# A change to a kernel

A Trainium2 kernel in raw Bass. Each change is traced through the code before it is run; then its result is given, and at the end why.

## The inputs

From the reference program:

~~~python
kernel_name = 'mk_conv_attn_hybrid_d2_conv_nhwc256_r2_6d79b2'
~~~

The reference program's inputs, by name, type and shape:

~~~text
x: float32 [8, 32, 32, 128]
L0_conv_W1: float32 [128, 32]
L0_conv_b1: float32 [32]
L0_conv_W2: float32 [32, 72]
L0_conv_b2: float32 [72]
L1_attn_norm1_g: float32 [128]
L1_attn_norm1_b: float32 [128]
L1_attn_Wq: float32 [128, 128]
L1_attn_Wkv: float32 [128, 128]
L1_attn_Wproj: float32 [128, 128]
L1_attn_bproj: float32 [128]
L1_attn_norm2_g: float32 [128]
L1_attn_norm2_b: float32 [128]
L1_attn_W1: float32 [512, 128]
L1_attn_b1: float32 [512]
L1_attn_W2: float32 [128, 512]
L1_attn_b2: float32 [128]
L1_ffn_router_w: float32 [8, 128]
L1_ffn_w1: float32 [8, 341, 128]
L1_ffn_w2: float32 [8, 128, 341]
L1_ffn_w3: float32 [8, 341, 128]
~~~

## The kernel

This version passes the check below. Parts that the changes do not touch are left out, as marked.

~~~python
from contextlib import ExitStack
import numpy as np
import concourse.bass as bass
from concourse import mybir
F32 = mybir.dt.float32
F32R = mybir.dt.float32r
ALU = mybir.AluOpType
ACT = mybir.ActivationFunctionType
AX = mybir.AxisListType
P = 128
BATCH, SIDE = 8, 32
PIX = SIDE * SIDE
TOK = BATCH * PIX
TILES = TOK // P
BT = PIX // P
CHUNK = 512
CT = CHUNK // P
TAPS, GROUPS, GCH = 9, 8, 16
RED = P // 4
# ... lines 20 to 25 left out
PADI = SIDE + 2
# ... lines 27 to 37 left out
C_ALL = C_END + TAPS * P
# ... lines 39 to 41 left out
def constants():
# ... lines 43 to 46 left out
    for t in range(TAPS):
        c[p, C_END + t * P + (t * P + p) // TAPS] = 1.0
# ... lines 49 to 53 left out
    for n, inside in enumerate((key >= 1, key >= 0, key < SPAN // WIN - 1)):
        c[:, C_MASK + n * SPAN:C_MASK + (n + 1) * SPAN] = np.where(near & inside, 0.0, NEG)
    c[:, C_HI] = (p < 2 * RED) | (p == 3 * RED)
    c[:, C_LO] = ((p >= 2 * RED) & (p < 3 * RED)) | (p == 3 * RED + 1)
# ... lines 58 to 61 left out
    tile, choice = np.divmod(np.arange(2 * TILES), 2)
# ... lines 63 to 65 left out
class Signal:
    def __init__(self, sem, each):
        self.sem, self.each = sem, each
    def at(self, i, n):
        return i * self.each + n
def conv_attn_moe(nc, x, w_red, b_red, w_tap, b_tap, n1g, n1b, wq, wkv, wproj, bproj,
# ... lines 72 to 75 left out
    with ExitStack() as ctx:
        def sb(name, shape, dt=F32, scope=ctx):
            return scope.enter_context(nc.sbuf_tensor(name, shape, dt))
        def ps(name, shape, scope=ctx):
            return scope.enter_context(nc.psum_tensor(name, shape, F32))
        def sem(name, scope=ctx):
# ... lines 82 to 86 left out
        res = sb("res", [P, TILES, P])
# ... lines 88 to 92 left out
        col = sb("col", [P, 12])
        N1G, N1B, N2G, N2B, BRED, BUP = 0, 1, 2, 3, 4, 5
        bproj_row = sb("bproj_row", [P, P])
        bdown_row = sb("bdown_row", [P, P])
        w_redT = sb("w_redT", [P, 3 * RED])
        w_taps = sb("w_taps", [P, TAPS * P], F32R)
# ... lines 99 to 108 left out
        banks = [ps(f"bank{n}", [P, CHUNK]) for n in range(8)]
        with ExitStack() as ph:
# ... lines 111 to 114 left out
            rawt = sb("rawt", [P, TAPS * GROUPS], scope=ph)
            hi_t = sb("hi_t", [P, TAPS * GROUPS], F32R, scope=ph)
            lo_t = sb("lo_t", [P, TAPS * GROUPS], F32, scope=ph)
# ... lines 118 to 120 left out
            high = sem("high", ph)
# ... lines 122 to 134 left out
            with nc.Block() as block:
                @block.sync
                def _(sp):
                    sp.dma_start(cst[:, :], consts[:, 0:C_END]).then_inc(loaded, 16)
                    for k, w in enumerate((wq, wkv, wproj)):
# ... lines 140 to 144 left out
                def _(act):
                    with nc.allow_non_contiguous_dma(reason="vectors with one value per partition"):
                        for n, v in ((N1G, n1g), (N1B, n1b), (N2G, n2g), (N2B, n2b)):
                            act.dma_start(col[:, n:n + 1], v.rearrange("(p a) -> p a", a=1)).then_inc(loaded, 16)
                        for k in range(3):
                            act.dma_start(col[k * RED:(k + 1) * RED, BRED:BRED + 1], b_red.rearrange("(p a) -> p a", a=1)).then_inc(loaded, 16)
                        act.dma_start(col[:, BUP:BUP + CT], b_up.rearrange("(k p) -> p k", p=P)).then_inc(loaded, 16)
                    act.dma_start(bproj_row[:, :], bproj.rearrange("(a c) -> a c", a=1).to_broadcast([P, P])).then_inc(loaded, 16)
                    act.dma_start(bdown_row[:, :], b_down.rearrange("(a c) -> a c", a=1).to_broadcast([P, P])).then_inc(loaded, 16)
                    for k in range(3):
                        act.dma_start(w_redT[:, k * RED:(k + 1) * RED], w_red).then_inc(loaded, 16)
                    act.wait_ge(cleared, 1)
                    for k in range(3):
                        act.dma_start(rawt[k * RED:(k + 1) * RED, :], w_tap).then_inc(loaded, 16)
                    for k in range(2):
                        act.dma_start(rawt[3 * RED + k:3 * RED + k + 1, :], b_tap.rearrange("(a e) -> a e", a=1)).then_inc(loaded, 16)
                    for g, (_, pieces) in enumerate(groups):
                        act.wait_ge(turned, g + 1)
                        for (rows, a, b), dst, low in pieces[:None if pieces[-1][2] is not None else -1]:
                            ins = nc.scalar.activation(dst, banks[g % 8][0:rows, a:b] if len(dst.shape) == 2 else
                                                       banks[g % 8][0:rows, a:b].rearrange("p (k c) -> p k c", c=P), ACT.Copy)
                        ins.then_inc(high, 1)
                n_loads = 1 + 3 + 3 + 4 + 3 + 1 + 2 + 3 + 3 + 2
                @block.tensor
                def _(pe):
                    pe.wait_ge(loaded, 16 * n_loads)
                    for g, (turns, pieces) in enumerate(groups):
                        if g >= 8:
                            pe.wait_ge(emptied, g - 7)
                        for src, rows, cols, at in turns:
                            ins = pe.transpose(banks[g % 8][0:cols, at:at + rows], src, ident[0:rows, 0:rows])
                        ins.then_inc(turned, 1)
                @block.vector
                def _(dve):
# ... lines 179 to 182 left out
                    dve.wait_ge(tap_step, 1)
                    dve.tensor_tensor(lo_t[:, :], rawt[:, :], hi_t[:, :].bitcast(F32), ALU.subtract).then_inc(tap_step, 1)
                    dve.wait_ge(tap_step, 2)
                    dve.tensor_scalar(lo_t[:, :], lo_t[:, :], cst[:, C_LO:C_LO + 1], None, ALU.mult).then_inc(tap_step, 1)
                    dve.wait_ge(tap_step, 3)
                    dve.scalar_tensor_tensor(rawt[:, :], hi_t[:, :].bitcast(F32), cst[:, C_HI:C_HI + 1], lo_t[:, :],
                                             ALU.mult, ALU.add).then_inc(tap_step, 1)
                    dve.wait_ge(tap_step, 4)
                    dve.tensor_copy(w_taps[:, :].rearrange("p (g c k) -> p g c k", g=GROUPS, k=TAPS),
                                    rawt[:, :].rearrange("p (g a k) -> p g a k", g=GROUPS, a=1)
                                    .to_broadcast([P, GROUPS, GCH, TAPS]))
                    for g, (_, pieces) in enumerate(groups):
                        dve.wait_ge(high, g + 1)
                        (rows, a, b), dst, low = pieces[-1]
                        src = banks[g % 8][0:rows, a:b]
                        if len(dst.shape) == 3:
                            src = src.rearrange("p (k c) -> p k c", c=P)
                        if low is not None:
                            dve.tensor_tensor(low, src, dst.bitcast(F32), ALU.subtract).then_inc(emptied, 1)
                        else:
                            dve.tensor_copy(dst, src).then_inc(emptied, 1)
        with ExitStack() as ph:
            HALF = 2
            STEPS = HALF * TAPS
# ... lines 207 to 226 stand in the diff
            gsd = sb("gsd", [P, 1], scope=ph)
            grstd = sb("grstd", [P, 1], scope=ph)
# ... lines 229 to 238 stand in the diff
                    eng.wait_ge(S[name], count)
            def images(eng, step):
                for n in (-1, 0):
                    step(n, n % 2, lambda d: 0 <= n + d)
                with eng.Fori(0, (BATCH - 2) // 2) as i:
                    for s in range(2):
# ... lines 245 to 251 stand in the diff
                    sp.dma_start(sel, consts[:, C_END:C_ALL].rearrange("p (t c) -> p t c", c=P)).then_inc(S["sel_loaded"], 16)
                    for b in range(BATCH):
                        if b >= 2:
                            sp.wait_ge(S["x_turned"], b - 1)
                            sp.wait_ge(S["x_kept"], b - 1)
                        sp.dma_start(stage[b % 2][:, :, :], x_t[:, b * BT:(b + 1) * BT, :]).then_inc(x_loaded[b % 2], 16)
# ... lines 258 to 278 stand in the diff
                            for j in range(CT):
                                ins = pe.transpose(backb[:, j * P:(j + 1) * P], conv_cm[h][:, j * P:(j + 1) * P], ident)
                            ins.then_inc(S["conv_turned"], 1)
                        def turn():
                            pe.wait_ge(x_loaded[1 - s], (n + s) * 8 + 16)
                            w(pe, "redu_ready", HALF * (n + 1))
                            for h in range(HALF):
                                for j in range(CT):
                                    ins = pe.transpose(xcm[h][:, j * P:(j + 1) * P], stage[1 - s][:, h * CT + j, :], ident)
                            ins.then_inc(S["x_turned"], 1)
                        def average(of, value, result):
                            w(pe, of, n + 2)
                            pe.matmul(misc[:, 0:1], cst[:, C_GN:C_GN + P], value[:, :], start=True, stop=True).then_inc(S[result], 1)
                        def reduce(h):
                            w(pe, "normed", HALF * (n + 2))
# ... lines 294 to 319 stand in the diff
                    act.preload_act_table(ACT.Sqrt)
                    def step(n, s, has):
                        def keep_x():
                            act.wait_ge(x_loaded[1 - s], (n + s) * 8 + 16)
                            act.activation(tok[:, bass.ds((n + 1) * BT, BT), :], stage[1 - s][:, :, :], ACT.Copy).then_inc(S["x_kept"], 1)
                        def deviation():
                            w(act, "gsd_set", n + 2)
                            act.activation(gsd[:, :], gvar[:, :], ACT.Sqrt, bias=eps5[:, 0:1]).then_inc(S["gsd"], 1)
                        def normalise(h):
                            w(act, "gvec", n + 2)
                            act.activation(norm[1 - s][:, 1 + 16 * h:17 + 16 * h, 1:1 + SIDE],
                                           xcm[h][:, :].rearrange("p (h w) -> p h w", w=SIDE), ACT.Identity,
# ... lines 332 to 366 stand in the diff
                    for s in range(2):
                        dve.memset(norm[s][:, :, :], 0.0)
                        for h in range(HALF):
# ... lines 370 to 377 stand in the diff
                        def linked(k):
                            w(dve, "chain", CHAIN * (n + 1) + k)
                        def stats():
                            w(dve, "x_turned", n + 2)
                            for h in range(HALF):
                                ins = dve.bn_stats(bnst[:, h, :], xcm[h][:, :])
                            link(ins)
                        def channel_means():
                            linked(1)
                            dve.tensor_reduce(cstat[:, :], bnst[:, :, 1::3], AX.XY, ALU.add).then_inc(S["cmean"], 1)
                        def group_mean():
                            w(dve, "gmean", n + 2)
# ... lines 390 to 405 stand in the diff
                        def scale():
                            w(dve, "gsd", n + 2)
                            w(dve, "normed", HALF * (n + 1))
# ... lines 409 to 420 stand in the diff
                            dve.tensor_tensor(tiles, backb[:, :].rearrange("p (j c) -> p j c", c=P), tiles, ALU.add).then_inc(S["t0"], 1)
                        def t0_stats(n, h, j):
# ... lines 423 to 455 stand in the diff
                    images(dve, step)
                    dve.drain()
        def norm_scales(first, tag):
            with ExitStack() as ph:
                sd = sb("sd" + tag, [P, TILES], scope=ph)
                v2 = sb("v2" + tag, [P, TILES], scope=ph)
                step, rooted = sem("step" + tag, ph), sem("rooted" + tag, ph)
                mean = sb("mean" + tag, [P, TILES], scope=ph)
                var = sb("var" + tag, [P, TILES], scope=ph)
                half = sb("half" + tag, [P, TILES], scope=ph)
                folded = sem("folded" + tag, ph)
                with nc.Block() as block:
                    @block.scalar
                    def _(act):
                        act.wait_ge(folded, 7)
                        nc.scalar.activation(sd[:, :], var[:, :], ACT.Sqrt, bias=eps5[:, 0:1]).then_inc(rooted, 1)
                        if first:
                            act.wait_ge(step, 4)
                            nc.scalar.activation(sd[:, :], v2[:, :], ACT.Sqrt, bias=eps5[:, 0:1]).then_inc(rooted, 1)
                    @block.vector
                    def _(dve):
                        me, mo = bst[:, :, 1], bst[:, :, 4]
                        fold = [
                            lambda: dve.tensor_tensor(mean[:, :], me, mo, ALU.add),
                            lambda: dve.tensor_tensor(half[:, :], me, mo, ALU.subtract),
                            lambda: dve.tensor_tensor(var[:, :], bst[:, :, 2], bst[:, :, 5], ALU.add),
                            lambda: dve.tensor_scalar(mean[:, :], mean[:, :], 0.5, None, ALU.mult),
                            lambda: dve.scalar_tensor_tensor(half[:, :], half[:, :], 0.25, half[:, :], ALU.mult, ALU.mult),
                            lambda: dve.tensor_scalar(var[:, :], var[:, :], 1.0 / P, None, ALU.mult),
                            lambda: dve.tensor_tensor(var[:, :], var[:, :], half[:, :], ALU.add),
                        ]
                        for n, part in enumerate(fold):
# ... lines 488 to 492 left out
                        dve.scalar_tensor_tensor(sc_b[:, :], mean[:, :], -1.0, sc_a[:, :], ALU.mult, ALU.mult).then_inc(step, 1)
                        if first:
                            dve.tensor_tensor(v2[:, :], var[:, :], sc_a[:, :], ALU.mult).then_inc(step, 1)
                            dve.wait_ge(step, 3)
                            dve.tensor_tensor(v2[:, :], v2[:, :], sc_a[:, :], ALU.mult).then_inc(step, 1)
# ... lines 498 to 500 left out
                            dve.tensor_tensor(sc_c[:, :], sc_c[:, :], sc_a[:, :], ALU.mult).then_inc(step, 1)
                            dve.wait_ge(step, 6)
                            dve.scalar_tensor_tensor(sc_d[:, :], mean[:, :], -1.0, sc_c[:, :], ALU.mult, ALU.mult).then_inc(step, 1)
        norm_scales(True, "_1")
        with ExitStack() as ph:
            ht = [sb(f"ht{s}", [P, BT, P], scope=ph) for s in range(2)]
            hcm = sb("hcm", [P, PIX + 2 * WIN], scope=ph)
# ... lines 508 to 510 left out
            qcm = sb("qcm", [P, PIX], scope=ph)
            ek = sb("ek", [P, PIX], scope=ph)
            ekt = sb("ekt", [P, BT, P], scope=ph)
            q0 = sb("q0", [HD, PIX], scope=ph)
            k0 = sb("k0", [HD, PIX + 2 * WIN], scope=ph)
# ... lines 516 to 521 left out
            acm = res[:, (BATCH - 1) * BT:BATCH * BT, :].rearrange("p j c -> p (j c)")
# ... lines 523 to 541 left out
            S = {name: sem("a_" + name, ph) for name in
                 ("done0", "done1", "act_read0", "act_read1", "dve_read0", "dve_read1", "bordered",
                  "ht_ready", "kv_ready", "kmax_ready", "u_raw", "u_ready", "u_kept", "q_exp", "qs_ready",
                  "s_shift", "s_exp", "s_ready", "stats", "link0", "link1")}
            def w(eng, name, count):
                if not isinstance(count, int) or count > 0:
                    eng.wait_ge(S[name], count)
            def images(eng, step):
                for n in (-2, -1, 0):
                    step(n, n % 2, lambda d: 0 <= n + d)
                with eng.Fori(0, (BATCH - 4) // 2) as i:
# ... lines 553 to 556 left out
            def bank(s, name):
                return banks[(s * len(ORDER) + [k for _, k in ORDER].index(name)) % 8]
            def done(eng, part, image, name):
                w(eng, f"done{part}", len(JOBS[part]) * image + JOBS[part].index(name) + 1)
            def was_read(eng, part, image, name):
                who, order = ("act_read", BY_ACT[part]) if name in BY_ACT[part] else ("dve_read", BY_DVE[part])
                w(eng, f"{who}{part}", len(order) * image + order.index(name) + 1)
            with nc.Block() as block:
                @block.tensor
                def _(pe):
                    def step(n, s, has):
# ... lines 568 to 579 left out
                        def keys(name, c):
                            a = WIN + c * CHUNK
                            return pe.matmul(bank(s, name)[:, :], wkeyT[:, :], hcm[:, a:a + CHUNK], start=True, stop=True)
                        def first_keys(name, c):
                            a = WIN + c * CHUNK
                            return pe.matmul(bank(s, name)[0:HD, :], wqkvT[:, P:P + HD], hcm[:, a:a + CHUNK], start=True, stop=True)
# ... lines 586 to 620 left out
                        def attend(name, c):
                            pe.matmul(bank(s, name)[:, :], ctxs[:, :], qcm[:, c * CHUNK:(c + 1) * CHUNK],
                                      start=True, stop=False, skip_group_check=True)
                            for t in range(CT):
                                j = c * CT + t
                                o = bank(s, name)[0:HD, t * P:(t + 1) * P]
                                pe.matmul(o, va[s][:, j, :], pta[:, j, :], start=False, stop=False, skip_group_check=True)
                                ins = pe.matmul(o, vb[s][:, j, :], ptb[:, j, :], start=False, stop=True, skip_group_check=True)
# ... lines 629 to 671 left out
                def _(act):
                    act.preload_act_table(ACT.Exp)
                    act.wait_ge(S["bordered"], 1)
                    def step(n, s, has):
# ... lines 676 to 678 left out
                        def residual(tiles):
                            w(act, "stats", n)
                            w(act, "u_kept", n)
                            for j in tiles:
                                t = next_ * BT + j
                                ins = act.activation(u[1 - s][:, j, :], tok[:, bass.ds(t, 1), :].rearrange("p a c -> p (a c)"),
                                                     ACT.Identity, bias=sc_b[:, bass.ds(t, 1)], scale=sc_a[:, bass.ds(t, 1)])
                            ins.then_inc(S["u_raw"], 1)
                        def h_out(c):
                            done(act, 0, next_, f"HT{c}")
                            read(0, act.activation(hcm[:, WIN + c * CHUNK:WIN + (c + 1) * CHUNK], bank(s, f"HT{c}")[:, :],
                                                   ACT.Identity, bias=col[:, N1B:N1B + 1], scale=col[:, N1G:N1G + 1]))
                        def kv_out(m):
                            done(act, 0, next_, f"QKV{m}")
                            act.activation(kvt[:, 2 * m:2 * m + 2, :],
                                           bank(s, f"QKV{m}")[:, :].rearrange("p (h c) -> p h c", h=2)[:, :, P:2 * P],
                                           ACT.Copy).then_inc(S["kv_ready"], 1)
                        def key_out(c):
                            w(act, "kmax_ready", next_ + 1)
                            b = bank(s, f"KEY{c}")
                            act.activation(q0[:, c * CHUNK:(c + 1) * CHUNK], b[0:HD, :], ACT.Copy)
                            read(0, act.activation(ek[:, c * CHUNK:(c + 1) * CHUNK], b[:, :], ACT.Exp,
                                                   bias=nkmax[:, 0:1], accum_out=ksum[:, c:c + 1]))
                        def first_key_out(c):
                            done(act, 0, next_, f"K0{c}")
                            read(0, act.activation(k0[:, WIN + c * CHUNK:WIN + (c + 1) * CHUNK], bank(s, f"K0{c}")[0:HD, :], ACT.Copy))
                        def value_out():
                            done(act, 0, next_, "V")
                            vv = bank(s, "V")[:, 0:BT * 2 * HD].rearrange("p (j k e) -> p j k e", j=BT, k=2)
                            act.activation(va[1 - s][:, :, :], vv[:, :, 0, :], ACT.Copy)
                            read(0, act.activation(vb[1 - s][:, :, :], vv[0:SPAN - P, :, 1, :], ACT.Copy))
# ... lines 710 to 712 left out
                        def k_turned(c):
                            done(act, 1, n, f"EKT{c}")
                            read(1, act.activation(ekt[:, c * CT:(c + 1) * CT, :],
                                                   bank(s, f"EKT{c}")[:, :].rearrange("p (j c) -> p j c", c=P), ACT.Copy))
# ... lines 717 to 734 left out
                        def keep():
                            was_read(act, 1, n - 1, "Y1")
                            act.activation(res[:, bass.ds((n - 1) * BT, BT), :], u[1 - s][:, :, :], ACT.Copy).then_inc(S["u_kept"], 1)
# ... lines 738 to 774 left out
                def _(pool):
# ... lines 776 to 783 left out
                def _(dve):
# ... lines 785 to 787 left out
                    dve.sem_inc(S["bordered"], 1)
                    def step(n, s, has):
                        next_ = n + 1
                        count = [0, 0]
                        def link(part, ins):
                            ins.then_inc(S[f"link{part}"], 1)
                            count[part] += 1
                            w(dve, f"link{part}", LINKS[part] * (n + 1 - part) + count[part])
                        def read(part, ins):
                            ins.then_inc(S[f"dve_read{part}"], 1)
                        def norm(c):
# ... lines 799 to 810 left out
                        def k_max():
# ... lines 812 to 815 left out
                            dve.tensor_reduce(nkmax[:, :], kmax[:, :], AX.X, ALU.max, negate=True).then_inc(S["kmax_ready"], 1)
                        def q_out(m):
# ... lines 818 to 822 left out
                            dve.tensor_tensor(q4, q4, r.rearrange("p (h g a) -> p h g a", h=2, a=1).to_broadcast([P, 2, HEADS, HD]),
                                              ALU.mult).then_inc(S["qs_ready"], 1)
# ... lines 825 to 829 left out
                        def scores_in(m):
# ... lines 831 to 840 left out
                            dve.tensor_reduce(nmax[:, 2 * m:2 * m + 2], sm[m % 2][:, :, :], AX.X, ALU.max, negate=True).then_inc(S["s_shift"], 1)
# ... lines 842 to 856 left out
                        def stats():
# ... lines 858 to 860 left out
                            ins.then_inc(S["stats"], 1)
# ... lines 862 to 903 left out
        with ExitStack() as ph:
# ... lines 905 to 915 left out
            def w(eng, name, count):
                if not isinstance(count, int) or count > 0:
                    eng.wait_ge(S[name], count)
# ... lines 919 to 927 left out
            with nc.Block() as block:
                @block.sync
                def _(sp):
                    sp.wait_ge(padded, 1)
                    for e in range(EXPERTS):
                        for raw, w_ in ((raw1, w1), (raw3, w3)):
                            sp.dma_start(raw[:, e, 0:2, :], w_[e, 0:2 * P, :].rearrange("(k p) c -> p k c", p=P)).then_inc(w_loaded, 16)
                            sp.dma_start(raw[0:HT[2][1], e, 2, :], w_[e, 2 * P:HID, :]).then_inc(w_loaded, 16)
                @block.tensor
                def _(pe):
# ... lines 938 to 962 left out
                def _(act):
                    act.preload_act_table(ACT.Gelu)
                    def step(n, s, has):
                        if has(2):
                            w(act, "ht_turned", n + 3)
                            w(act, "h_low", n + 1)
                            act.activation(hv[s][:, :], turnb[s][:, :], ACT.Identity, bias=col[:, N2B:N2B + 1],
                                           scale=col[:, N2G:N2G + 1]).then_inc(S["h_full"], 1)
                        for k in range(UPS):
                            if has(1):
# ... lines 973 to 975 left out
                                act.activation(gv[1 - s][:, k, :], upb[k][:, :], ACT.Gelu,
                                               bias=col[:, BUP + k:BUP + k + 1]).then_inc(S["gelu"], 1)
# ... lines 978 to 983 left out
                def _(pool):
# ... lines 985 to 995 left out
                def _(dve):
                    def step(n, s, has):
# ... lines 998 to 1007 left out
                        if has(-1):
# ... lines 1009 to 1011 left out
                            ins.then_inc(S["stats"], 1)
                        if has(2):
                            w(dve, "h_high", n + 3)
                            dve.tensor_tensor(hl[s][:, :], hv[s][:, :], hh[s][:, :].bitcast(F32), ALU.subtract).then_inc(S["h_low"], 1)
# ... lines 1016 to 1032 left out
        with ExitStack() as ph:
            NB = 4
# ... lines 1035 to 1060 left out
            at = (NB + 2) * CT
# ... lines 1062 to 1074 left out
            def w(eng, name, i, n):
                eng.wait_ge(S[name].sem, S[name].at(i, n))
# ... lines 1077 to 1079 left out
            with nc.Block() as block:
                @block.sync
                def _(sp):
# ... lines 1083 to 1086 left out
                    for s in range(NB):
                        sp.wait_ge(kept[s], 16 * (TOK // CHUNK // NB))
                @block.tensor
                def _(pe):
# ... lines 1091 to 1125 left out
                    with pe.Fori(0, 2 * TILES // RING) as i:
                        for r in range(RING):
# ... lines 1128 to 1130 left out
                            pe.matmul(banks[6][:, 0:COLS], is_lo[r][:, :], is_hi[r][:, :], start=False, stop=True,
                                      skip_group_check=True).then_inc(S["hot_used"].sem, 1)
                @block.scalar
                def _(act):
                    act.preload_act_table(ACT.Exp)
                    with act.Fori(0, TOK // CHUNK // NB) as i:
                        for s in range(NB):
                            w(act, "turned", i, s + 1)
                            act.activation(hc[s % 2], banks[s % 2][:, :], ACT.Copy).then_inc(S["hc_ready"].sem, 1)
                    act.wait_ge(to_exp, 1)
                    act.activation(prob[:, :, :], prob[:, :, :], ACT.Exp).then_inc(expd, 1)
                    for g, (_, dst, low) in enumerate(groups):
                        act.wait_ge(w_turned, g + 1)
                        b = banks[g % W_BANKS]
                        if low is not None:
# ... lines 1146 to 1148 left out
                            act.activation(dst, b[:, 0:HIDP], ACT.Copy).then_inc(w_out, 1)
                        else:
                            tail = HT[-1][1]
                            act.activation(dst[:, 0:2, :], b[:, 0:2 * P].rearrange("p (k c) -> p k c", c=P), ACT.Copy)
                            act.activation(dst[0:tail, 2, :], b[0:tail, 2 * P:3 * P], ACT.Copy).then_inc(w_out, 1)
                    lo = slot[:, :, :].rearrange("p t k -> p (t k)")
                    with act.Fori(0, 2 * TILES // RING) as i:
                        for r in range(0, RING, 2):
                            w(act, "hot_used", i, r + 1)
                            act.activation(is_lo[r][:, :], cst[:, C_COL:C_COL + P], ACT.Square, bias=lo[:, bass.ds(i * RING + r, 1)],
                                           scale=-1.0).then_inc(S["squared"].sem, 1)
                        for r in range(0, RING, 2):
                            w(act, "squared", i, r // 2 + 1)
                            act.activation(is_lo[r][:, :], is_lo[r][:, :], ACT.Relu, bias=cst[:, C_ONES:C_ONES + 1],
                                           scale=-1.0).then_inc(S["hot_lo"].sem, 1)
                @block.gpsimd
                def _(pool):
                    for g, (_, dst, low) in enumerate(groups):
                        if low is not None:
                            pool.wait_ge(w_out, g + 1)
                            pool.tensor_tensor(low, whole_w[g % W_BANKS], dst.bitcast(F32), ALU.subtract).then_inc(w_low, 1)
                @block.vector
                def _(dve):
# ... lines 1172 to 1197 left out
                    dve.tensor_tensor(prob[:, :, :], prob[:, :, :], each(rmax[:, :]), ALU.subtract).then_inc(to_exp, 1)
# ... lines 1199 to 1263 left out
                    with dve.Fori(0, 2 * TILES // RING) as i:
                        for r in range(RING):
# ... lines 1266 to 1269 left out
                            dve.tensor_scalar(is_hi[r][:, :], cst[:, C_COL:C_COL + COLS], hi[:, bass.ds(q, 1)], cst[:, bass.ds(C_NAME + q, 1)],
                                              ALU.is_equal, ALU.mult).then_inc(S["hot"].sem, 1)
                    dve.wait_ge(S["hot_used"].sem, S["hot_used"].at(2 * TILES // RING, RING))
# ... lines 1273 to 1280 left out
        with ExitStack() as ph:
# ... lines 1282 to 1300 left out
            def w(eng, name, n):
                eng.wait_ge(S[name].sem, n + 1)
            with nc.Block() as block:
                @block.gpsimd
                def _(pool):
# ... lines 1306 to 1341 left out
                def _(pe):
# ... lines 1343 to 1392 left out
                def _(act):
                    def split_x(n, r):
                        w(act, "x_turned", n)
                        act.activation(xh[r % 2][:, :], xb[:, 0:P], ACT.Copy).then_inc(S["x_high"].sem, 1)
# ... lines 1397 to 1406 left out
                    with act.Fori(0, SLOTS // R) as i:
                        for s in range(R):
# ... lines 1409 to 1415 left out
                            act.activation(yt[s][:, :], yb[s % 2][:, 0:P], ACT.Copy).then_inc(S["y_ready"].sem, 1)
                @block.vector
                def _(dve):
                    def split_x(n, r):
                        w(dve, "x_high", n)
                        dve.tensor_tensor(xl[r % 2][:, :], xb[:, 0:P], xh[r % 2][:, :].bitcast(F32), ALU.subtract).then_inc(S["x_low"].sem, 1)
                    def gate_h(n, r):
                        w(dve, "silu", n)
                        w(dve, "h3", n)
                        dve.tensor_tensor(hm[r % 2][:, :], h3b[r % 2][:, 0:HIDP], sl[r % 2][:, :], ALU.mult).then_inc(S["h_ready"].sem, 1)
# ... lines 1426 to 1449 left out
        with ExitStack() as ph:
# ... lines 1451 to 1456 left out
            with nc.Block() as block:
                @block.sync
                def _(sp):
# ... lines 1460 to 1466 left out
                def _(act):
# ... lines 1468 to 1483 left out
                def _(dve):
# ... lines 1485 to 1493 left out
                def _(pool):
# ... lines 1495 to 1519 left out
~~~

## The check

Each version is built for the chip and then run in the instruction-level simulator with its race detector on. The run must end, and the outputs must be finite and agree with the reference within bounds. A version can fail by a data race, a semaphore race, a deadlock, NaN or inf, wrong values, a read of memory that it has not written, or a refusal by the build. The simulator fills memory that was never written with NaN and refuses most reads of bytes that still belong to an earlier tile.

## Change 1, to the kernel above

~~~diff
--- before.py
+++ after.py
@@ -207,20 +207,26 @@
             stage = [sb(f"stage{s}", [P, BT, P], scope=ph) for s in range(2)]
             norm = [sb(f"norm{s}", [P, PADI, PADI], scope=ph) for s in range(2)]
             redu = [[sb(f"redu{s}{h}", [P, CHUNK], F32R, scope=ph) for h in range(HALF)] for s in range(2)]
-            PR, TR, LAG = 6, 2, 5
-            high_ = [sb(f"high{s}", [P, CHUNK], F32R, scope=ph) for s in range(PR)]
-            low_ = [sb(f"low{s}", [P, CHUNK], F32R, scope=ph) for s in range(PR)]
-            whole = [g in (7, 13) for g in range(STEPS)]
-            SPLIT = STEPS - sum(whole)
-            nth_split = [sum(not w_ for w_ in whole[:g]) for g in range(STEPS)]
+            redu_full = [sb(f"redu_full{h}", [P, CHUNK], scope=ph) for h in range(HALF)]
+            SEQ = (1, 0, 2, 3, 4, 6, 8, 5, 7)
+            BY_POOL = (1, 3)
+            by_pool = [SEQ[g % TAPS] in BY_POOL for g in range(STEPS)]
+            POOLED = sum(by_pool)
+            KEPT = STEPS - POOLED
+            nth_pool = [sum(by_pool[:g]) for g in range(STEPS)]
+            nth_dve = [g - nth_pool[g] for g in range(STEPS)]
+            TB = 2
+            QUAD = P // 4
+            ROUNDS = (tuple(enumerate((0, 2, 4, 6))), tuple(enumerate((2, 4, 6, 8))), tuple(enumerate((1, 3, 5, 7))))
+            NR = len(ROUNDS)
+            LAST_ROUND = {0: 1, 2: 2, 4: 2, 6: 2, 8: 2, 1: 3, 3: 3, 5: 3, 7: 3}
             sel = res[:, 0:TAPS, :]
             conv_cm = [res[:, TAPS + h * CT:TAPS + (h + 1) * CT, :].rearrange("p j c -> p (j c)") for h in range(HALF)]
             at = TAPS + HALF * CT
-            prod = [res[:, at + r * CT:at + (r + 1) * CT, :].rearrange("p j c -> p (j c)") for r in range(PR)]
-            sel_r = sb("sel_r", [P, TAPS * P], F32R, scope=ph)
+            prod = [res[:, at + t * CT:at + (t + 1) * CT, :].rearrange("p j c -> p (j c)") for t in range(TAPS)]
+            tapc = [sb(f"tapc{r}", [P, CHUNK], scope=ph) for r in range(2)]
             bnst = sb("bnst", [P, HALF, 6], scope=ph)
             cstat = sb("cstat", [P, 1], scope=ph)
-            dev4 = sb("dev4", [P, HALF, 2], scope=ph)
             gmean = sb("gmean", [P, 1], scope=ph)
             cvar = sb("cvar", [P, 1], scope=ph)
             gvar = sb("gvar", [P, 1], scope=ph)
@@ -229,10 +235,11 @@
             gshift = sb("gshift", [P, 1], scope=ph)
             S = {name: sem("c_" + name, ph) for name in
                  ("bordered", "x_kept", "x_turned", "cmean", "cvar", "gmean", "gvar", "gsd_set", "gsd", "chain", "gvec", "normed",
-                  "reduced", "redu_high", "redu_ready", "taps", "products", "highs", "lows", "prod_used",
-                  "conv_kept", "conv_turned", "t0", "sel_loaded", "sel_ready")}
+                  "reduced", "redu_high", "redu_ready", "taps", "products", "tap_copied", "pool_products", "rounds",
+                  "conv_kept", "conv_turned", "t0", "sel_loaded")}
             x_loaded = [sem(f"x_loaded{s}", ph) for s in range(2)]
-            T0_AT = (1, LAG + 5)
+            TURN_AT = (13, 4)
+            T0_AT = (15, 6)
             CHAIN = 6
             def w(eng, name, count):
                 if not isinstance(count, int) or count > 0:
@@ -245,7 +252,18 @@
                         step(i * 2 + s + 1, 1 - s, lambda d: True)
                 for n in (BATCH - 1, BATCH):
                     step(n, n % 2, lambda d: n + d < BATCH)
+            def tap_read(eng, n, g):
+                if g < 0:
+                    n, g = n - 1, g + STEPS
+                if by_pool[g]:
+                    w(eng, "tap_copied", n * POOLED + nth_pool[g] + 1)
+                else:
+                    w(eng, "products", n * KEPT + nth_dve[g] + 1)
+            def product_free(eng, n, g):
+                h, j = divmod(g, TAPS)
+                w(eng, "rounds", (n * HALF + h - 1) * NR + LAST_ROUND[SEQ[j]])
             xcm, tapb, convb, backb, misc = banks[0:2], banks[2:4], banks[4:6], banks[6], banks[7]
+            dev4 = misc[:, 8:8 + 2 * HALF].rearrange("p (h k) -> p h k", h=HALF)
             with nc.Block() as block:
                 @block.sync
                 def _(sp):
@@ -258,21 +276,22 @@
                 @block.tensor
                 def _(pe):
                     def step(n, s, has):
-                        def sums(n, s, g):
-                            h, t = divmod(g, TAPS)
-                            if whole[g]:
-                                w(pe, "products", n * STEPS + g + 1)
-                            else:
-                                w(pe, "lows", n * SPLIT + nth_split[g] + 1)
-                            if t == 0:
+                        def sums(n, h, r):
+                            for t in {t for _, t in ROUNDS[r]}:
+                                g = h * TAPS + SEQ.index(t)
+                                if by_pool[g]:
+                                    need["pool"] = max(need["pool"], nth_pool[g] + 1)
+                                else:
+                                    need["dve"] = max(need["dve"], nth_dve[g] + 1)
+                            w(pe, "products", n * KEPT + need["dve"])
+                            w(pe, "pool_products", n * POOLED + need["pool"])
+                            if r == 0:
                                 w(pe, "conv_kept", HALF * (n - 1) + h + 1)
-                            select, r = sel_r[:, t * P:(t + 1) * P], g % PR
-                            if whole[g]:
-                                ins = pe.matmul(convb[h][:, :], select.bitcast(F32), prod[r], start=(t == 0), stop=(t == TAPS - 1))
-                            else:
-                                pe.matmul(convb[h][:, :], select, high_[r][:, :], start=(t == 0), stop=False)
-                                ins = pe.matmul(convb[h][:, :], select, low_[r][:, :], start=False, stop=(t == TAPS - 1))
-                            ins.then_inc(S["prod_used"], 1)
+                            for q, t in ROUNDS[r]:
+                                rows = slice(q * QUAD, (q + 1) * QUAD)
+                                ins = pe.matmul(convb[h][rows, :], sel[:, t, rows], prod[t], start=(r == 0), stop=(r == NR - 1),
+                                                skip_group_check=True)
+                            ins.then_inc(S["rounds"], 1)
                         def turn_back(n, h):
                             w(pe, "conv_kept", HALF * n + h + 1)
                             w(pe, "t0", HALF * n + h)
@@ -294,26 +313,32 @@
                             pe.matmul(xcm[h][0:3 * RED, :], w_redT[:, :], norm[1 - s][:, 1 + 16 * h:17 + 16 * h, 1:1 + SIDE],
                                       start=True, stop=True).then_inc(S["reduced"], 1)
                         norm_parts = {0: turn, 4: lambda: average("cmean", cstat, "gmean"),
-                                      7: lambda: average("cvar", cvar, "gvar"),
-                                      13: lambda: reduce(0), 14: lambda: reduce(1)}
+                                      6: lambda: average("cvar", cvar, "gvar"),
+                                      12: lambda: reduce(0), 13: lambda: reduce(1)}
+                        need = {"dve": 0, "pool": 0}
                         for g in range(STEPS):
                             if has(0):
                                 w(pe, "redu_ready", HALF * n + g // TAPS + 1)
-                                w(pe, "products", n * STEPS + g - TR + 1)
-                                t = g % TAPS
-                                pe.matmul(tapb[g % TR][:, :], w_taps[:, t * P:(t + 1) * P], redu[s][g // TAPS][:, :],
+                                tap_read(pe, n, g - TB)
+                                t = SEQ[g % TAPS]
+                                pe.matmul(tapb[g % TB][:, :], w_taps[:, t * P:(t + 1) * P], redu[s][g // TAPS][:, :],
                                           start=True, stop=True).then_inc(S["taps"], 1)
                             if has(1) and g in norm_parts:
                                 norm_parts[g]()
-                            if g >= LAG and has(0):
-                                sums(n, s, g - LAG)
-                            elif g < LAG and has(-1):
-                                sums(n - 1, 1 - s, STEPS + g - LAG)
-                            if g == TAPS - 1 + LAG + 2 and has(0):
+                            if has(0):
+                                if g in (7, 8, 10):
+                                    sums(n, 0, (7, 8, 10).index(g))
+                                if g in (16, 17):
+                                    sums(n, 1, (16, 17).index(g))
+                            if g == 1 and has(-1):
+                                need = {"dve": KEPT, "pool": POOLED}
+                                sums(n - 1, 1, 2)
+                                need = {"dve": 0, "pool": 0}
+                            if g == TURN_AT[0] and has(0):
                                 turn_back(n, 0)
-                            if g == LAG + 1 and has(-1):
+                            if g == TURN_AT[1] and has(-1):
                                 turn_back(n - 1, 1)
-                    pe.wait_ge(S["sel_ready"], 1)
+                    pe.wait_ge(S["sel_loaded"], 16)
                     images(pe, step)
                 @block.scalar
                 def _(act):
@@ -332,35 +357,54 @@
                                            bias=gshift[:, 0:1], scale=grstd[:, 0:1]).then_inc(S["normed"], 1)
                         def reduced_high(h):
                             w(act, "reduced", HALF * (n + 1) + h + 1)
+                            w(act, "redu_ready", HALF * n + h + 1)
+                            r = slice(0, RED)
+                            act.activation(redu_full[h][r, :], xcm[h][r, :], ACT.Identity, bias=col[r, BRED:BRED + 1])
                             act.activation(redu[1 - s][h][0:3 * RED, :], xcm[h][0:3 * RED, :], ACT.Identity,
                                            bias=col[0:3 * RED, BRED:BRED + 1]).then_inc(S["redu_high"], 1)
+                        def copy_tap(g):
+                            w(act, "taps", n * STEPS + g + 1)
+                            w(act, "pool_products", n * POOLED + nth_pool[g] - 1)
+                            act.activation(tapc[nth_pool[g] % 2][:, :], tapb[g % TB][:, :], ACT.Copy).then_inc(S["tap_copied"], 1)
                         def keep_conv(n, h):
-                            w(act, "prod_used", n * STEPS + (h + 1) * TAPS)
+                            w(act, "rounds", (n * HALF + h + 1) * NR)
                             w(act, "conv_turned", HALF * (n - 1) + h + 1)
                             act.activation(conv_cm[h], convb[h][:, :], ACT.Copy).then_inc(S["conv_kept"], 1)
-                        norm_parts = {2: keep_x, 7: deviation, 9: lambda: normalise(0), 10: lambda: normalise(1),
-                                      13: lambda: reduced_high(0), 14: lambda: reduced_high(1)}
+                        norm_parts = {1: keep_x, 6: deviation, 8: lambda: normalise(0), 10: lambda: normalise(1),
+                                      12: lambda: reduced_high(0), 14: lambda: reduced_high(1)}
                         for g in range(STEPS):
-                            if has(0) and not whole[g]:
-                                w(act, "products", n * STEPS + g + 1)
-                                w(act, "prod_used", n * STEPS + g - PR + 1)
-                                act.activation(high_[g % PR][:, :], prod[g % PR], ACT.Copy).then_inc(S["highs"], 1)
+                            if has(0) and by_pool[g]:
+                                copy_tap(g)
                             if has(1) and g in norm_parts:
                                 norm_parts[g]()
-                            if g == TAPS - 1 + LAG and has(0):
+                            if g == 11 and has(0):
                                 keep_conv(n, 0)
-                            if g == LAG - 1 and has(-1):
+                            if g == 2 and has(-1):
                                 keep_conv(n - 1, 1)
                     act.wait_ge(S["bordered"], 1)
                     images(act, step)
                 @block.gpsimd
                 def _(pool):
                     def step(n, s, has):
+                        def low_part(h):
+                            w(pool, "redu_high", HALF * (n + 1) + h + 1)
+                            r = slice(0, RED)
+                            pool.tensor_tensor(redu[1 - s][h][r, :], redu_full[h][r, :], redu[1 - s][h][r, :].bitcast(F32),
+                                               ALU.subtract).then_inc(S["redu_ready"], 1)
                         for g in range(STEPS):
-                            if has(0) and not whole[g]:
-                                w(pool, "highs", n * SPLIT + nth_split[g] + 1)
-                                pool.tensor_tensor(low_[g % PR][:, :], prod[g % PR], high_[g % PR][:, :].bitcast(F32),
-                                                   ALU.subtract).then_inc(S["lows"], 1)
+                            if has(0) and by_pool[g]:
+                                h, j = divmod(g, TAPS)
+                                t = SEQ[j]
+                                w(pool, "tap_copied", n * POOLED + nth_pool[g] + 1)
+                                product_free(pool, n, g)
+                                dy, dx = divmod(t, 3)
+                                pool.tensor_tensor(prod[t].rearrange("p (h w) -> p h w", w=SIDE),
+                                                   tapc[nth_pool[g] % 2][:, :].rearrange("p (h w) -> p h w", w=SIDE),
+                                                   norm[s][:, 16 * h + dy:16 * h + dy + 16, dx:dx + SIDE],
+                                                   ALU.mult).then_inc(S["pool_products"], 1)
+                            if has(1) and g in (13, 15):
+                                low_part((13, 15).index(g))
+                    pool.wait_ge(S["bordered"], 1)
                     images(pool, step)
                 @block.vector
                 def _(dve):
@@ -370,8 +414,6 @@
                             dve.memset(redu[s][h][3 * RED:P, :].bitcast(F32), 1.0)
                     dve.drain()
                     dve.sem_inc(S["bordered"], 1)
-                    dve.wait_ge(S["sel_loaded"], 16)
-                    dve.tensor_copy(sel_r[:, :], sel.rearrange("p t c -> p (t c)")).then_inc(S["sel_ready"], 1)
                     def step(n, s, has):
                         def link(ins):
                             ins.then_inc(S["chain"], 1)
@@ -390,16 +432,16 @@
                             link(dve.tensor_scalar(gmean[:, :], misc[:, 0:1], 0.25, None, ALU.mult))
                         def deviations():
                             linked(2)
-                            link(dve.tensor_scalar(dev4[:, :, :], bnst[:, :, 1::3], gmean[:, 0:1], None, ALU.subtract))
+                            link(dve.tensor_scalar(dev4, bnst[:, :, 1::3], gmean[:, 0:1], None, ALU.subtract))
                         def squares():
                             linked(3)
-                            link(dve.tensor_tensor(dev4[:, :, :], dev4[:, :, :], dev4[:, :, :], ALU.mult))
+                            link(dve.scalar_tensor_tensor(dev4, bnst[:, :, 1::3], gmean[:, 0:1], dev4, ALU.subtract, ALU.mult))
                         def variances():
                             linked(4)
-                            link(dve.scalar_tensor_tensor(dev4[:, :, :], bnst[:, :, 2::3], 2.0 * HALF / PIX, dev4[:, :, :], ALU.mult, ALU.add))
+                            link(dve.scalar_tensor_tensor(dev4, bnst[:, :, 2::3], 2.0 * HALF / PIX, dev4, ALU.mult, ALU.add))
                         def channel_variances():
                             linked(5)
-                            dve.tensor_reduce(cvar[:, :], dev4[:, :, :], AX.XY, ALU.add).then_inc(S["cvar"], 1)
+                            dve.tensor_reduce(cvar[:, :], dev4, AX.XY, ALU.add).then_inc(S["cvar"], 1)
                         def group_variance():
                             w(dve, "gvar", n + 2)
                             dve.tensor_scalar(gvar[:, :], misc[:, 0:1], 0.25, None, ALU.mult).then_inc(S["gsd_set"], 1)
@@ -409,12 +451,7 @@
                             link(dve.reciprocal(grstd[:, :], gsd[:, :]))
                         def shift():
                             linked(6)
-                            dve.scalar_tensor_tensor(gshift[:, :], gmean[:, :], -1.0, grstd[:, :], ALU.mult, ALU.mult).then_inc(S["gvec"], 1)
-                        def low_part(h):
-                            w(dve, "redu_high", HALF * (n + 1) + h + 1)
-                            r = slice(RED, 2 * RED)
-                            dve.scalar_tensor_tensor(redu[1 - s][h][r, :], xcm[h][r, :], col[r, BRED:BRED + 1],
-                                                     redu[1 - s][h][r, :].bitcast(F32), ALU.add, ALU.subtract).then_inc(S["redu_ready"], 1)
+                            dve.tensor_scalar(gshift[:, :], gmean[:, :], grstd[:, 0:1], -1.0, ALU.mult, ALU.mult).then_inc(S["gvec"], 1)
                         def t0(n, h):
                             w(dve, "conv_turned", HALF * n + h + 1)
                             tiles = tok[:, bass.ds(n * BT + h * CT, CT), :]
@@ -423,33 +460,33 @@
                             t = n * BT + h * CT + j
                             dve.bn_stats(bst[:, bass.ds(t, 1), :].rearrange("p a k -> p (a k)"),
                                          tok[:, bass.ds(t, 1), :].rearrange("p a c -> p (a c)"))
-                        norm_parts = {1: [stats], 2: [channel_means], 5: [group_mean], 6: [deviations, squares, variances, channel_variances],
-                                      7: [group_variance], 8: [scale, shift],
-                                      15: [lambda: low_part(0)], 16: [lambda: low_part(1)]}
-                        for g in range(STEPS + 1):
+                        norm_parts = {1: [stats], 2: [channel_means], 5: [group_mean, deviations, squares, variances, channel_variances],
+                                      7: [group_variance], 8: [scale, shift]}
+                        for g in range(STEPS):
                             if has(1):
                                 for part in norm_parts.get(g, []):
                                     part()
-                            if g == T0_AT[0] and has(-1):
-                                t0(n - 1, 0)
+                            if g == T0_AT[0] and has(0):
+                                t0(n, 0)
                             if g == T0_AT[1] and has(-1):
                                 t0(n - 1, 1)
-                            if g == T0_AT[0] + 1 and has(-1):
-                                w(dve, "t0", HALF * n - 1)
+                            if g == T0_AT[0] + 1 and has(0):
+                                w(dve, "t0", HALF * n + 1)
                             if g == T0_AT[1] + 1 and has(-1):
                                 w(dve, "t0", HALF * n)
-                            if has(0) and g < STEPS:
-                                h, t = divmod(g, TAPS)
+                            if has(0) and not by_pool[g]:
+                                h, j = divmod(g, TAPS)
+                                t = SEQ[j]
                                 w(dve, "taps", n * STEPS + g + 1)
-                                w(dve, "prod_used", n * STEPS + g - PR + 1)
+                                product_free(dve, n, g)
                                 dy, dx = divmod(t, 3)
-                                dve.tensor_tensor(prod[g % PR].rearrange("p (h w) -> p h w", w=SIDE),
-                                                  tapb[g % TR][:, :].rearrange("p (h w) -> p h w", w=SIDE),
+                                dve.tensor_tensor(prod[t].rearrange("p (h w) -> p h w", w=SIDE),
+                                                  tapb[g % TB][:, :].rearrange("p (h w) -> p h w", w=SIDE),
                                                   norm[s][:, 16 * h + dy:16 * h + dy + 16, dx:dx + SIDE],
                                                   ALU.mult).then_inc(S["products"], 1)
-                            if g == T0_AT[0] + 1 and has(-1):
+                            if g == T0_AT[0] + 1 and has(0):
                                 for j in range(CT):
-                                    t0_stats(n - 1, 0, j)
+                                    t0_stats(n, 0, j)
                             if g == T0_AT[1] + 1 and has(-1):
                                 for j in range(CT):
                                     t0_stats(n - 1, 1, j)
~~~

### Trace

1. The hunks, in order.
 - Buffers: `high_`, `low_`, `sel_r` and the SBUF `dev4` go. `redu_full`, `tapc` and nine `prod` slots in `res` come, with the tables SEQ, BY_POOL, ROUNDS, LAST_ROUND.
 - Semaphores: `tap_copied`, `pool_products`, `rounds` replace `highs`, `lows`, `prod_used`; `sel_ready` goes. T0_AT moves and TURN_AT is new.
 - `tap_read` and `product_free` are added; `dev4` becomes columns 8 to 11 of `misc` (bank 7).
 - PE: `sums` becomes three rounds of 32-row matmuls into `convb`, and the schedule moves.
 - ACT: `redu_full` and `copy_tap` are added, and `keep_conv` waits on `rounds`.
 - Pool: does products for taps 1 and 3, and `low_part`.
 - DVE: loses `sel_r` and `low_part`, its chain uses the PSUM `dev4`, `gshift` is rewritten, and products are in SEQ order.

2. Tables. `by_pool` is true at g = 0, 3, 9, 12, so POOLED=4 and KEPT=14. `nth_pool` is 0, 1, 2, 3 at those g. `res` use is 9 + 8 + 36 = 53 tiles of 64, so it fits. SBUF falls by 24 KiB plus 4.5 KiB and rises by 8 KiB, so no space question arises.

3. Do three rounds give the whole convolution? The constant is `(t * P + p) // TAPS`, so tap t reaches channels: 0: 0-14, 1: 14-28, 2: 28-42, 3: 42-56, 4: 56-71, 5: 71-85, 6: 85-99, 7: 99-113, 8: 113-127. Quadrant 0 needs taps 0, 1, 2; quadrant 1 needs 2, 3, 4; quadrant 2 needs 4, 5, 6; quadrant 3 needs 6, 7, 8. ROUNDS gives q0: 0,2,1; q1: 2,4,3; q2: 4,6,5; q3: 6,8,7. Every needed pair occurs once and no other matters. LAST_ROUND agrees: tap 0 ends in round 1, taps 2, 4, 6, 8 in round 2, odd taps in round 3.

4. Are four `start=(r == 0)` matmuls in one bank safe? The Trainium skill's PSUM page makes the zero region bank × written quadrants, so each clears only its own 32 rows. Output starts are 0, 32, 64, 96, which the TensorE page lists as column tile positions. Both operands are plain F32, `sel` and `prod` being views of `res`. Matmuls complete in program order, so the increment on the fourth covers all four. A builder rule against an output at partition 96 is not visible; it stays a small doubt.

5. Tap banks. PE tap g waits `tap_read(pe, n, g - TB)`. At n=1: g=0 looks at (0,16), `products` ≥ 0+12+1=13; g=2 looks at tap 0, `tap_copied` ≥ 5; g=5 looks at tap 3, `tap_copied` ≥ 6; g=17 looks at 15, `products` ≥ 14+11+1=26. At n=0, g=0 and 1 are non-positive and skipped. Each is the actual reader of the slot being overwritten.

6. `tapc` has two slots. The copy with index k within image n waits `pool_products` ≥ 4n+k-1, which is the product of index k-2 finished. Four per image keeps parity. Pool reads after `tap_copied` ≥ 4n+k+1. This closes on the two counts.

7. `prod[t]` overwrite. `product_free` waits `(n * HALF + h - 1) * NR + LAST_ROUND[...]`. For n=0, h=0 it is -3+3 or less, skipped; n=0, h=1, t=1 gives 3; n=7, h=0, t=2 gives 39+2=41. PE issues rounds strictly in half order, so the count names the last reader. On the read side, round 0 of half 0 needs t=6 at g=5, `products` ≥ 14n+4; round 2 needs 7 DVE products and 2 Pool ones. At g==1 of the next step `need` is set to 14 and 4 with argument n-1, then reset; the closure sees the rebinding since both are locals of `step`.

8. Can the schedule deadlock? Step n, middle trip. Pool g=0 needs `rounds` 6n, issued at PE g=1 after tap 1; tap 1 needs DVE's last product of n-1 and `redu_ready` 2n+1, raised in step n-1. PE tap 2 needs the ACT copy at g=0, which needs `pool_products` 4n-1, all before. Half 1: Pool g=9 needs 6n+3, issued at PE g=10; tap 10 needs DVE g=8. That round needs DVE g=8 and Pool g=3. PE tap 11 needs ACT copy 9, whose wait is 4n+1. No cycle.

9. The normalisation chain in the same step: DVE g=2 `cmean`, PE g=4, DVE g=5 through `cvar`, PE g=6, DVE g=7 `gsd_set`, ACT g=6 `gsd`, DVE g=8 `gvec`, ACT g=8 and 10, PE g=12 and 13, ACT g=12 and 14, Pool g=13 and 15. While ACT blocks at g=6, PE up to g=6 needs only copies 0 and 3 and `keep_conv` at 2, already issued. ACT's copy at 12 needs PE's tap 12, issued before `reduce(0)`. CHAIN still counts six links: stats, group mean, deviations, squares, variances, scale.

10. Convolution output: `keep_conv(n, 0)` at ACT 11 needs rounds 6n+3 (PE g=10); `turn_back(n,0)` at PE 13; `t0(n,0)` at DVE 15. `keep_conv(n-1,1)` at ACT 2 needs 6n (PE g=1); PE turns at 4; DVE adds at 6. `t0` waits are 2n+1 and 2n, matching the increment order. The last image ends in step 8 through the `has(-1)` branches. `tok` for image n is written by `keep_x` in step n-1, earlier on ACT than `keep_conv(n,0)`, so the DVE add is ordered behind it.

11. `norm[1 - s]` is now also read by Pool. Could `normalise` at step n overwrite it while Pool still multiplies for image n-1? ACT's copy at g=0 waits only 4n-1, leaving one product open. The copy at g=3 waits 4n+1-1=4n, all of them, and precedes `normalise(0)` at g=8. In steps -1 and 0 no earlier image exists. It closes at the g=3 copy.

12. `redu` rows. The weights are high on rows 0-63 and low on 64-95. Low activations now sit in rows 0-31 instead of 32-63, both under high weights, so the three terms are the same. `redu_full[h]` is overwritten after `redu_ready` ≥ 2n+h+1, Pool's read for image n. Pool reads it after `redu_high`, incremented on the ACT instruction behind its write; ScalarE is strict FIFO. Pool's operands are all SBUF. `redu` itself was last read by taps of n-1, earlier on PE than the `reduce` ACT waits for. PE's `turn` waits `redu_ready` 2(n+1), which follows ACT's last read of `xcm`.

13. `dev4` in bank 7: DVE writes F32 words, and each instruction has one PSUM tensor input, the other being `bnst`; `squares` gives (x-m)·dev4, the same square. The old form would have had two PSUM inputs; it was rewritten. PE writes `misc` next after `cvar`, which follows the last `dev4` read, and the mean was read at link 2. No bank overlap. `gshift` = gmean·grstd·(-1), legal with one pointer scalar and one immediate.

14. Start-up: PE waits `sel_loaded` 16 directly, Pool waits `bordered`. Every semaphore checked has one incrementing engine, `redu_ready` now Pool alone.

15. Weighing: no fault was found. The riskiest new access is ACT's write of `norm[1 - s]` against Pool's reads, closed by `w(act, "pool_products", n * POOLED + nth_pool[g] - 1)` at g=3. The remaining doubt is an unseen builder rule on 32-row outputs. The forecast is a pass.

Verdict before the run: it passes the check (chance of passing: 84 in 100).

### Result

The version passed the check. It also gave the right result on a Trainium2 chip.

## Why change 1 passed

A near version failed with a data race:

~~~text
RaceCondition: Serialization hazard (Pool instruction with Q7 core 0 reading SBUF partitions 32-47 then Pool instruction with Q7 core 2 reading SBUF partitions 32-47): the earlier instruction is Pool instruction #7 and engine Pool is only synchronized with Pool instructions through #6 when the current instruction issues; two Q7 cores both reading, or both writing, the same 16 SBUF partitions at the same time can corrupt data and hang the Pool engine (seen on trn2 hardware). Make the Pool engine wait for the earlier instruction's completion before it issues the current one.
Earlier instruction:
[cut]
~~~

From that version to this one:

~~~diff
--- before.py
+++ after.py
@@ -359,5 +359,5 @@
                             w(act, "reduced", HALF * (n + 1) + h + 1)
                             w(act, "redu_ready", HALF * n + h + 1)
-                            r = slice(RED, 2 * RED)
+                            r = slice(0, RED)
                             act.activation(redu_full[h][r, :], xcm[h][r, :], ACT.Identity, bias=col[r, BRED:BRED + 1])
                             act.activation(redu[1 - s][h][0:3 * RED, :], xcm[h][0:3 * RED, :], ACT.Identity,
@@ -389,5 +389,5 @@
                         def low_part(h):
                             w(pool, "redu_high", HALF * (n + 1) + h + 1)
-                            r = slice(RED, 2 * RED)
+                            r = slice(0, RED)
                             pool.tensor_tensor(redu[1 - s][h][r, :], redu_full[h][r, :], redu[1 - s][h][r, :].bitcast(F32),
                                                ALU.subtract).then_inc(S["redu_ready"], 1)
~~~

The change gives the Pool engine two kinds of instruction: a tap product over all 128 partitions and `low_part` over 32. No line of the Pool code waits on a semaphore that Pool itself increments, so any order between two Pool instructions comes only through other engines. Cores are counted from the operand's start partition, so the start of `low_part` decides which core touches which rows.

Here `r = slice(0, RED)` starts at 0. In `low_part` core 0 handles partitions 0-15 and core 1 handles 16-31, and the product, which also starts at 0, gives those rows to the same cores.

The near version had `slice(RED, 2 * RED)`. Its `low_part` put core 0 on 32-47, while a product puts core 2 there. The message reports core 0, then core 2, reading 32-47, with Pool synchronized only through #6; of the Pool instructions shown, only `low_part` puts core 0 there and only a product puts core 2 there, so the pair is `low_part` followed by a product. The product's waits on `tap_copied` and `rounds` do not order it behind that `low_part`.

The deciding rule, that two cores must not both read or both write the same 16 partitions at once, comes from the message. The Trainium skill's GPSIMD page adds that consecutive Pool instructions are no barrier between cores. The ACT line moved with it so that `redu_full` holds the same rows. The sums are unaffected, since rows 0-31 and 32-63 both lie under the high weights of `C_HI`.

The trace in hindsight. The pass was forecast without its main reason. Step 12 came nearest: it showed that moving the low activations to rows 0-31 keeps the three terms, but for Pool it checked only the order against ACT and that the operands are in SBUF. Which core touches which partitions was never asked.

Step 13 is false in "each instruction has one PSUM tensor input, the other being `bnst`": `deviations` reads `bnst` and no PSUM tensor, and `channel_variances` reads `dev4` alone. No instruction has two PSUM inputs, so its conclusion stands. The other counts recompute, including 13, 26, 41 and 4n.

The result settles step 4's doubt about an output at partition 96: the build accepts it. The chip result was also right.

To carry over. When work over a partition sub-range joins full-height work on the Pool engine, map each instruction's Q7 cores from its operand's start partition.
